# A change to a kernel

A Trainium2 kernel in raw Bass. Each change is traced through the code before it is run; then its result is given, and at the end why.

## The inputs

From the reference program:

~~~python
kernel_name = 'mk_macaron_d1_jaxref_r8_01b902'
~~~

The reference program's inputs, by name, type and shape:

~~~text
L0_attn_x: float32 [1, 1024, 256]
L0_attn_ln1_g: float32 [256]
L0_attn_ln1_b: float32 [256]
L0_attn_ln2_g: float32 [256]
L0_attn_ln2_b: float32 [256]
L0_attn_tm_g: float32 [256]
L0_attn_tm_b: float32 [256]
L0_attn_time_decay: float32 [256]
L0_attn_time_first: float32 [256]
L0_attn_Wk: float32 [256, 256]
L0_attn_Wv: float32 [256, 256]
L0_attn_Wr: float32 [256, 256]
L0_attn_Wo: float32 [256, 256]
L0_attn_bo: float32 [256]
L0_attn_cm_g: float32 [256]
L0_attn_cm_b: float32 [256]
L0_attn_Wck: float32 [256, 1024]
L0_attn_Wcv: float32 [1024, 256]
L0_attn_Wcr: float32 [256, 256]
L0_ffn_norm1_w: float32 [256]
L0_ffn_norm2_w: float32 [256]
L0_ffn_wq: float32 [256, 2048]
L0_ffn_wk: float32 [256, 512]
L0_ffn_wv: float32 [256, 512]
L0_ffn_wo: float32 [2048, 256]
L0_ffn_gate_w: float32 [256, 8]
L0_ffn_w1: float32 [8, 256, 512]
L0_ffn_w3: float32 [8, 256, 512]
L0_ffn_w2: float32 [8, 512, 256]
~~~

## The kernel

This version passes the check below. Parts that the changes do not touch are left out, as marked.

~~~python
from contextlib import ExitStack
import numpy as np
import concourse.bass as bass
from concourse import mybir
F32 = mybir.dt.float32
F32R = mybir.dt.float32r
BF16 = mybir.dt.bfloat16
F16 = mybir.dt.float16
I32 = mybir.dt.int32
U32 = mybir.dt.uint32
ALU = mybir.AluOpType
ACT = mybir.ActivationFunctionType
AX = mybir.AxisListType
P = 128
T, D = 1024, 256
NT, DC = T // P, D // P
HEADS, KVH, HD = 16, 4, 128
REP = HEADS // KVH
E, F = 8, 512
FC = F // P
TOPK = 2
NS = (TOPK * T + E * (P - 1)) // P
RI = 1024
IC = RI // P
HALF = 512
SCALE = float(1.0 / np.sqrt(HD))
# ... lines 27 to 30 left out
RES = 0
TURNS = NT * (NT + 1) // 2
# ... lines 33 to 43 stand in the diff
    add("Pool", ("wo_split", 0, 0), 4.4, 0)
    for i in range(NT + (EARLY if more else 0)):
        for hd in range(REP if i >= EARLY else 0):
# ... lines 47 to 55 left out
        for j in range(i + 1):
            at = i + j / (i + 1)
# ... lines 58 to 67 left out
        for k in range(2):
            add("PE", ("out", i, k), 0.64, i + 1.3 + 0.2 * k, ("attn_low", i, 0), ("added", i, k - 1), ("out", i - 1, 1),
                ("wo_split", 0, 0))
            add("DVE", ("added", i, k), 0.95 if more or not k else 1.4, i + 1.3 + 0.2 * k, ("out", i, k), ("added", i, k - 1), ("added", i - 1, 1))
# ... lines 72 to 84 stand in the diff
        if step[:2] == ("scores", NT):
# ... lines 86 to 92 stand in the diff
        best = None
        for step, (engine, us, at, before) in steps.items():
# ... lines 95 to 101 stand in the diff
                    continue
                start = max([start] + [done[x] + 0.12 for x in left])
            rank = (max(start, free_at[engine] + SLACK[engine]), at, start)
            if best is None or rank < best[0]:
                best = (rank, start, step)
        _, start, step = best
# ... lines 108 to 114 stand in the diff
DUE = {"q1": -0.182, "q1_each": 0.383, "q0": 3.086, "q0_each": 0.322, "scores": -1.558, "max": 2.133, "exp": -0.895,
       "turn": -0.582, "high": 0.85, "low": 0.822, "values": 1.425, "attn_high": -0.768, "attn_low": 0.788,
       "out": -0.274, "added": 2.599, "project": -0.001, "crossed": 2.06, "straight": -2.935, "rotated": 0.513}
SLACK = {"PE": 0.15, "ACT": 0.05, "DVE": 0.15, "Pool": 0}
# ... lines 119 to 156 stand in the diff
C_SPARE = C_CHOICE + TOPK * NT
C_PLACE = C_SPARE + NS
C_ALL = C_PLACE + P
CHOICES = TOPK * NT
def constants():
# ... lines 162 to 165 left out
    ident = np.eye(P, dtype=np.float32)
    r = np.arange(P)
    mask = np.where(r[None, :] <= r[:, None], 0.0, -BIG).astype(np.float32)
    before = (r[:, None] < r[None, :]).astype(np.float32)
    small = np.zeros((P, C_ALL), np.float32)
    e = np.arange(E)
    small[:, C_KEY:C_KEY + E] = E - e
    small[:, C_THR:C_THR + E * E] = np.tile(np.where(e == 0, -1, P * e), E)
# ... lines 174 to 186 left out
def macaron(nc, a, out, scratch):
    rows_dram, y_dram, xsave_dram = scratch
    with ExitStack() as ctx:
        def sb(name, shape, dt=F32, c=ctx):
            return c.enter_context(nc.sbuf_tensor(name, shape, dt))
        def sem(name):
            return ctx.enter_context(nc.semaphore(name))
        ps = ctx.enter_context(nc.psum_tensor("ps", [P, 8, 512], F32))
# ... lines 195 to 207 left out
        probs = sb("probs", [P, 2, REP, T])
        flat = probs[:].rearrange("p a b t -> p (a b t)")
# ... lines 210 to 212 left out
        square = sb("square", [P, 3, P])
        ident = square[:, 0, :]
        square16 = sb("square16", [P, 3, P], BF16)
        ones16 = sb("ones16", [P, P], BF16)
        ones = sb("ones", [P, P])
        small = sb("small", [P, C_ALL])
        cols = sb("cols", [P, 2, 8])
        gate = sb("gate", [P, DC, E])
        place16 = sb("place16", [P, P], F16)
# ... lines 222 to 230 left out
        with ExitStack() as phase:
            tokT = sb("tokT", [P, 2, DC, T], F32R, c=phase)
            keysT = sb("keysT", [P, 2, T], F32R, c=phase)
            values = sb("values", [P, 2, NT, KVH * HD], F32R, c=phase)
            queriesT = sb("queriesT", [P, 2, REP, T], F32R, c=phase)
            straight = sb("straight", [P, 2, HALF], c=phase)
            crossed = sb("crossed", [P, 2, HALF], c=phase)
            probsT = sb("probsT", [P, 3, 2, REP * P], F32R, c=phase)
            attnT = sb("attnT", [P, 2, 2, REP * P], F32R, c=phase)
            w_in = sb("w_in", [P, DC, REP * HD + HD], c=phase)
# ... lines 241 to 248 stand in the diff
            w3 = experts[:, :, DC * F:2 * DC * F].rearrange("p e (c n) -> p e c n", c=DC)
            w2 = experts[:, :, 2 * DC * F:].rearrange("p e (c n) -> p e c n", c=FC)
# ... lines 251 to 260 left out
            first = sb("first", [P, E], c=phase)
# ... lines 262 to 284 left out
        with ExitStack() as phase:
# ... lines 286 to 291 left out
            rg = sb("rg", [P, 2, HALF], c=phase)
            ck_parts = sb("ck_parts", [P, 2, DC, RI], F32R, c=phase)
            cv_parts = sb("cv_parts", [P, 2, IC, D], F32R, c=phase)
            cr_parts = sb("cr_parts", [P, 2, DC, D], F32R, c=phase)
# ... lines 296 to 308 stand in the diff
            "tokT_high scores_ready max_ready exp_done rowinv_ready pool_step "
            "turn_done probsT_high probsT_low pv_done attnT_high attnT_low squared out_ps out_added xT_clear "
# ... lines 311 to 324 left out
        x_dram = a["L0_attn_x"].rearrange("a (t p) d -> p (a t) d", p=P)
# ... lines 326 to 332 left out
        wo_d = a["L0_ffn_wo"].rearrange("(g r p) d -> p g r d", p=P, g=KVH)
        def chunks(name):
            return a[name].rearrange("(c p) n -> p c n", p=P)
# ... lines 336 to 356 stand in the diff
                    return straight4[:, n % 4, :], crossed4[:, n % 4, :]
                return straight[:, n % 2, :], crossed[:, n % 2, :]
# ... lines 359 to 373 stand in the diff
                    with nc.allow_non_contiguous_dma(reason="256 single features"):
                        sp.dma_start(cols[:, :, n], column(name)).then_inc(S["cols_in"], 16)
                sp.dma_start(rope[:], a["c_rope"].rearrange("p (k t) -> p k t", k=2)).then_inc(S["consts_in"], 16)
                sp.dma_start(small[:], a["c_small"]).then_inc(S["consts_in"], 16)
                sp.dma_start(gate[:], chunks("L0_ffn_gate_w")).then_inc(S["consts_in"], 16)
            def load_expert(e):
                sp.dma_start(w1[:, e], a["L0_ffn_w1"][e].rearrange("(c p) n -> p c n", p=P)).then_inc(expert_in[e], 16)
                sp.dma_start(w3[:, e], a["L0_ffn_w3"][e].rearrange("(c p) n -> p c n", p=P)).then_inc(expert_in[e], 16)
                sp.dma_start(w2[:, e], a["L0_ffn_w2"][e].rearrange("(c p) n -> p c n", p=P)).then_inc(expert_in[e], 16)
            def attention_weights(f):
                def load(g, first=False):
# ... lines 385 to 390 stand in the diff
                        load_constants()
                    sp.dma_start(wo_in[:], wo_d[:, bass.ds(g, 1), :, :]).then_inc(S["wo_in"], 16)
                if f == 0:
                    load(0, True)
                else:
                    sp.wait_ge(S["ck_split_low"], 3)
                    sp.wait_ge(S["r_done"], NT // 2)
                    sp.wait_ge(S["u_done"], 1)
                    load(0)
                    sp.wait_ge(S["x_final"], 1)
                    sp.dma_start(xsave, x).then_inc(S["saved"], 16)
                for g in range(1, KVH):
                    sp.wait_ge(S["w_split"], 2 * (f * KVH + g))
                    sp.wait_ge(S["wo_split"], 2 * (f * KVH + g))
                    load(g)
            def moe(f):
# ... lines 407 to 420 left out
                if f == 0:
# ... lines 422 to 424 left out
                    for tile, src in ((Wv, "L0_attn_Wv"), (Wr, "L0_attn_Wr"), (Wo, "L0_attn_Wo"),
                                      (Wck, "L0_attn_Wck"), (Wcv, "L0_attn_Wcv"), (Wcr, "L0_attn_Wcr")):
                        sp.dma_start(tile[:], chunks(src)).then_inc(S["rwkv_in"], 16)
            attention_weights(0)
            moe(0)
            sp.wait_ge(S["turned"], 3 * NT)
            sp.dma_start(leftv, a["c_left"]).then_inc(S["left_in"], 16)
            attention_weights(1)
            sp.wait_ge(S["saved"], 16)
            moe(1)
            for n in range(NT // 2):
                sp.wait_ge(S["x_sum"], NT + 2 * n + 2)
                sp.dma_start(out_dram[:, 2 * n:2 * n + 2, :], x[:, 2 * n:2 * n + 2, :]).then_inc(S["stored"], 16)
# ... lines 438 to 445 stand in the diff
                pool.tensor_tensor(dst[:, 0], src, one, ALU.mult).then_inc(S[signal], 1)
                pool.wait_ge(S[signal], 2 * g_n + 1)
                pool.tensor_tensor(dst[:, 1], src, dst[:, 0].bitcast(F32), ALU.subtract).then_inc(S[signal], 1)
            def group(f, g, order):
                grp = Group(f, g, order)
                for what, i, k in order["Pool"]:
                    if what == "wo_split":
                        continue
                    if what == "w_split":
                        pool.wait_ge(S["projected_qk"], grp.qk_n(("q1", REP - 1)) + 1)
                        split(grp.gg + 1, w_qkv, w_in[:], "qkv_in", 32, "w_split")
                        continue
                    _, half, dst = qk_place(i, k)
                    n, (direct, across) = grp.qk_n((i, k)), grp.terms((i, k))
                    if what == "qk_low":
                        pool.wait_ge(S["qk_high"], len(_first) * f + grp.qk[i, k] + 1)
                        if grp.qk[i, k] or f:
                            pool.wait_ge(S["qk_ready"], n)
                        pool.tensor_tensor(dst[:, 1], direct, dst[:, 0].bitcast(F32), ALU.subtract
                                           ).then_inc(S["qk_ready"], 1)
                        continue
                    pool.wait_ge(S["cross_ready"], n + 1)
                    if what == "times_sines":
                        pool.tensor_tensor(across, across, rope[:, 1, half * HALF:(half + 1) * HALF], ALU.mult
                                           ).then_inc(S["sines_in"], 1)
                        continue
                    r = n - len(_first) * (f + 1)
                    pool.tensor_tensor(across, across, rope[:, 1, half * HALF:(half + 1) * HALF], ALU.mult
                                       ).then_inc(S["rotated"], 1)
                    pool.wait_ge(S["rotated"], 3 * r + 1)
                    pool.wait_ge(S["straight_ready"], n + 1)
                    pool.tensor_tensor(dst[:, 0], direct, across, ALU.add).then_inc(S["rotated"], 1)
                    pool.wait_ge(S["rotated"], 3 * r + 2)
# ... lines 479 to 485 stand in the diff
                pool.wait_ge(S["w_split"], 2 * KVH * f + 1)
                pool.tensor_tensor(w_qkv[:, 1], w_in[:], w_qkv[:, 0].bitcast(F32), ALU.subtract).then_inc(S["w_split"], 1)
            def value_weights(f):
                pool.wait_ge(S["wv_high"], f + 1)
                pool.tensor_tensor(w_v[:, 1], wv_in[:], w_v[:, 0].bitcast(F32), ALU.subtract).then_inc(S["wv_low"], 1)
            def attention(f):
# ... lines 492 to 501 stand in the diff
                par = tau % 2
# ... lines 503 to 529 left out
            def rwkv():
# ... lines 531 to 540 left out
                for t in range(NT):
                    place = slice(1 + t * P, 1 + (t + 1) * P)
# ... lines 543 to 553 left out
        def _(act):
# ... lines 555 to 559 left out
            def group(f, g, order):
                grp = Group(f, g, order)
                gg = grp.gg
# ... lines 563 to 569 stand in the diff
                        elif order is not FIRST:
                            act.wait_ge(S["qk_ready"], n - 1)
                        act.activation(across[0:64, :], ps[64:128, 2 * s, :], ACT.Copy, scale=scale)
                        act.activation(across[64:128, :], ps[0:64, 2 * s, :], ACT.Copy, scale=scale
                                       ).then_inc(S["cross_ready"], 1)
                    if what == "qk_high":
                        (direct, _), (_, _, dst) = grp.terms((i, k)), qk_place(i, k)
                        act.wait_ge(S["qk_sum"], len(_first) * f + grp.qk[i, k] + 1)
# ... lines 578 to 584 stand in the diff
                        act.wait_ge(S["max_ready"], n + 1)
                        act.activation(probs[:, i % 2, k, 0:w],
                                       ps[:, 2 * slot_n:2 * slot_n + 2, :].rearrange("p b n -> p (b n)")[:, 0:w], ACT.Exp,
                                       bias=negmax[:, m:m + 1], accum_out=rowsum[:, r:r + 1]).then_inc(S["exp_done"], 1)
                    if what == "high":
                        m = turns_before(i) + k
                        act.wait_ge(S["turn_done"], TURNS * gg + m + 1)
                        act.activation(probsT[:, m % 3, 0, :], ps[:, 4 + m % 2, :], ACT.Copy).then_inc(S["probsT_high"], 1)
                    if what == "attn_high":
                        act.wait_ge(S["pv_done"], NT * gg + i + 1)
                        act.activation(attnT[:, i % 2, 0, :], ps[:, 6 + i % 2, :], ACT.Copy).then_inc(S["attnT_high"], 1)
            def first_weights(f):
                act.wait_ge(S["qkv_in"], 32 * (KVH * f + 1))
                act.activation(w_qkv[:, 0], w_in[:], ACT.Copy).then_inc(S["w_split"], 1)
            def value_weights(f):
# ... lines 600 to 623 stand in the diff
                par = tau % 2
                if tau >= 2:
                    act.wait_ge(S["up_done"], NS * f + tau - 1)
                block = slice(k * DC * F, (k + 1) * DC * F)
                act.activation(parts13[:, par, 0, block], experts[:, bass.ds(e, 1), block], ACT.Copy
                               ).then_inc(S["w13_high"], 1)
            def take_xs(f, tau):
                par = tau % 2
                act.wait_ge(S["xs_turned"], NS * f + tau + 1)
                for c in range(DC):
                    last = act.activation(xsT[:, par, 0, c, :], ps[:, 4 + par, c * P:(c + 1) * P], ACT.Copy,
                                          scale=cols[:, c, N2:N2 + 1])
# ... lines 636 to 653 left out
            def moe(f):
                sqrt()
                u0 = NT * (TURN_OF[f] + 1)
                for n in range(2):
                    half = slice(n * NT // 2, (n + 1) * NT // 2)
# ... lines 659 to 686 left out
            def rwkv():
# ... lines 688 to 692 left out
                for n in range(4):
# ... lines 694 to 696 left out
                    act.activation(decay[:], leftv[:, th * HALF:(th + 1) * HALF], ACT.Exp,
                                   scale=cols[:, hc, TD:TD + 1]).then_inc(S["decay_done"], 1)
                    if n < 3:
                        parts, weights = ((ck_parts, Wck), (cv_parts, Wcv), (cr_parts, Wcr))[n]
# ... lines 701 to 713 left out
                for t in range(NT):
                    place = slice(1 + t * P, 1 + (t + 1) * P)
                    act.wait_ge(S["xT_ready"], 3 * NT + t + 1)
                    act.activation(xT_parts[:, 0, :, place], xT[:, :, place], ACT.Copy).then_inc(S["xT_high"], 1)
                for th in range(2):
                    if th:
                        first_weights(1)
                    for ic in range(IC + 1):
# ... lines 722 to 727 left out
                        if ic:
# ... lines 729 to 732 left out
                            act.activation(kT_high[:, ic - 1, :], relu[:, n % 4, :], ACT.Copy).then_inc(S["kT_high"], 1)
                    for t in range(4):
                        n = th * 4 + t
                        act.wait_ge(S["cv_done"], n + 1)
# ... lines 737 to 742 stand in the diff
            rwkv()
# ... lines 744 to 747 left out
        def _(dve):
            steps = [0]
            def link(ins):
                steps[0] += 1
                ins.then_inc(S["dve_step"], 1)
                dve.wait_ge(S["dve_step"], steps[0])
            n_std = [0]
            n_turn = [0]
# ... lines 756 to 777 left out
            def take_turned(gain, bias=None):
                u0 = NT * n_turn[0]
                n_turn[0] += 1
                for t in range(NT):
                    dve.wait_ge(S["turned"], u0 + t + 1)
                    src = ps[:, 4 + t % 4, 0:D].rearrange("p (c n) -> p c n", c=DC)
                    for c in range(DC):
                        dst = xT[:, c, 1 + t * P:1 + (t + 1) * P]
                        g = cols[:, c, gain:gain + 1]
                        if bias is None:
                            last = dve.tensor_scalar(dst, src[:, c, :], g, None, ALU.mult)
                        else:
                            last = dve.tensor_scalar(dst, src[:, c, :], g, cols[:, c, bias:bias + 1], ALU.mult, ALU.add)
# ... lines 791 to 802 stand in the diff
                two_norms(EPS, EPS)
                for t in range(NT):
# ... lines 805 to 825 stand in the diff
            def group(f, g, order):
                grp = Group(f, g, order)
                gg = grp.gg
                for what, i, k in order["DVE"]:
                    if what == "straight":
                        n, (direct, _), s = grp.qk_n((i, k)), grp.terms((i, k)), grp.slot(("project", i, k))
                        _, half, _ = qk_place(i, k)
                        dve.wait_ge(S["cross_ready"], n + 1)
# ... lines 834 to 840 stand in the diff
                        n, (direct, across) = grp.qk_n((i, k)), grp.terms((i, k))
                        dve.wait_ge(S["sines_in"], len(_first) * f + grp.qk[i, k] + 1)
                        dve.wait_ge(S["straight_ready"], n + 1)
                        dve.tensor_tensor(direct, direct, across, ALU.add).then_inc(S["qk_sum"], 1)
                    if what == "qk_low":
                        n, (direct, _), (_, _, dst) = grp.qk_n((i, k)), grp.terms((i, k)), qk_place(i, k)
                        dve.wait_ge(S["qk_high"], len(_first) * f + grp.qk[i, k] + 1)
                        dve.wait_ge(S["qk_ready"], n)
                        dve.tensor_tensor(dst[:, 1], direct, dst[:, 0].bitcast(F32), ALU.subtract
# ... lines 850 to 856 stand in the diff
                        dve.wait_ge(S["scores_ready"], softmax_n(gg, i, k) + 1)
                        dve.tensor_reduce(negmax[:, m:m + 1], ps[:, s:s + 2, :].rearrange("p b n -> p (b n)")[:, 0:w],
                                          AX.X, ALU.max, negate=True).then_inc(S["max_ready"], 1)
                    if what == "low":
                        m = turns_before(i) + k
                        dve.wait_ge(S["probsT_high"], TURNS * gg + m + 1)
                        dve.tensor_tensor(probsT[:, m % 3, 1, :], ps[:, 4 + m % 2, :], probsT[:, m % 3, 0, :].bitcast(F32),
                                          ALU.subtract).then_inc(S["probsT_low"], 1)
                    if what == "attn_low":
                        m = (i % 4) * REP
                        dve.wait_ge(S["attnT_high"], NT * gg + i + 1)
                        dve.tensor_tensor(attnT[:, i % 2, 1, :], ps[:, 6 + i % 2, :], attnT[:, i % 2, 0, :].bitcast(F32),
                                          ALU.subtract).then_inc(S["attnT_low"], 1)
# ... lines 870 to 968 left out
            def base(f, t):
                dve.wait_ge(S["x_back"], 16 * (f + 1))
                dve.scalar_tensor_tensor(out=h[:, t, :], in0=h[:, t, :], scalar=0.5, in1=x[:, t, :],
                                         op0=ALU.mult, op1=ALU.add).then_inc(S["base_ready"], 1)
            def moe(f):
                dve.wait_ge(S["squared"], NT * (f + 1))
                dve.tensor_scalar(var[:, 0, :], var[:, 1, :], EPS, None, ALU.add).then_inc(S["var_ready"], 1)
                rstds()
# ... lines 977 to 982 stand in the diff
                for tau in range(2):
# ... lines 984 to 1098 left out
            attention(1)
            moe(1)
# ... lines 1101 to 1107 stand in the diff
                if t >= 4:
                    pe.wait_ge(S["xT_ready"], u0 + t - 3)
                for c in range(DC):
                    last = pe.transpose(ps[:, 4 + t % 4, c * P:(c + 1) * P], src[:, t, c * P:(c + 1) * P], ident)
                last.then_inc(S["turned"], 1)
            def turn_tokens():
                for t in range(NT):
                    turn_token(t, y)
                n_turn[0] += 1
# ... lines 1117 to 1126 stand in the diff
                pe.matmul(dst, lhsT[0], rhs[0], start=start, stop=False)
                pe.matmul(dst, lhsT[1], rhs[0], start=False, stop=False)
                return pe.matmul(dst, lhsT[0], rhs[1], start=False, stop=stop)
            def parts(tensor, *index):
                index += (slice(None),) * (len(tensor.shape) - 2 - len(index))
                return [tensor[(slice(None), part) + index] for part in range(2)]
            def group(f, g, order):
                grp = Group(f, g, order)
                gg = grp.gg
# ... lines 1136 to 1168 stand in the diff
                        i %= NT
                        w = (i + 1) * P
                        q = parts(queriesT, k, slice(i * P, (i + 1) * P))
# ... lines 1172 to 1175 left out
                        last = pe.matmul(ps[:, 2 * s + i // 4, (i % 4) * P:(i % 4 + 1) * P], square16[:, 0, :], square16[:, 1, :],
                                         start=False, stop=True)
                        last.then_inc(S["scores_ready"], 1)
# ... lines 1179 to 1185 stand in the diff
                            pe.wait_ge(S["probsT_low"], TURNS * gg + m - 1)
                        for hd in range(REP):
                            last = pe.transpose(ps[:, 4 + m % 2, hd * P:(hd + 1) * P],
                                                probs[:, i % 2, hd, k * P:(k + 1) * P], ident)
                        last.then_inc(S["turn_done"], 1)
# ... lines 1191 to 1196 stand in the diff
                        last = products(ps[:, 6 + i % 2, :], parts(values, k, slice(g * HD, (g + 1) * HD)), [probsT[:, m % 3, 0], probsT[:, m % 3, 1]],
                                        k == 0, k == i)
                        if k == i:
                            last.then_inc(S["pv_done"], 1)
                    if what == "out":
                        if k == 0:
                            if i == 0:
                                pe.wait_ge(S["wo_split"], 2 * (gg + 1))
                            pe.wait_ge(S["attnT_low"], NT * gg + i + 1)
                        else:
                            pe.wait_ge(S["out_added"], REP * (NT * gg + i) + 2)
# ... lines 1208 to 1233 left out
            def down(f, tau):
# ... lines 1235 to 1240 left out
                for c in range(FC):
                    place = slice(2 * DC * F + c * D, 2 * DC * F + (c + 1) * D)
# ... lines 1243 to 1284 left out
            def rwkv():
# ... lines 1286 to 1316 left out
                for th in range(2):
# ... lines 1318 to 1331 left out
                    for t in range(4):
                        n = th * 4 + t
                        for ic in range(IC):
                            place = slice(t * P, (t + 1) * P)
# ... lines 1336 to 1366 left out
~~~

## The check

Each version is built for the chip and then run in the instruction-level simulator with its race detector on. The run must end, and the outputs must be finite and agree with the reference within bounds. A version can fail by a data race, a semaphore race, a deadlock, NaN or inf, wrong values, a read of memory that it has not written, or a refusal by the build. The simulator fills memory that was never written with NaN and refuses most reads of bytes that still belong to an earlier tile.

## Change 1, to the kernel above

~~~diff
--- before.py
+++ after.py
@@ -33,11 +33,12 @@
 SOFT = NT * REP
 def turns_before(i):
     return i * (i + 1) // 2
-def group_order(more):
+def group_order(more, opening=False):
     steps = {}
     def add(engine, step, us, place, *before):
         steps[step] = (engine, us, place + DUE.get(step[0], 0.0), [x for x in before if x in steps])
-    blocks = [("q1", k, DUE["q1"] + DUE["q1_each"] * k) for k in range(REP)]
+    blocks = [("kk", 1, DUE["q1"] - DUE["q1_each"])] if opening else []
+    blocks += [("q1", k, DUE["q1"] + DUE["q1_each"] * k) for k in range(REP)]
     if more:
         blocks += [("q0", k, DUE["q0"] + DUE["q0_each"] * k) for k in range(REP)] + [("k", 0, 6.9), ("k", 1, 7.1)]
     later = []
@@ -72,13 +73,20 @@
     for n, (w, k, at) in enumerate(blocks):
         before = [(what, *blocks[n - 1][:2]) for what in ("project", "crossed", "straight", "rotated")] if n else [None] * 4
         two = [(what, *blocks[n - 2][:2]) for what in ("rotated",)] if n > 1 else [None]
-        free = {"q1": None, "q0": ("scores", 3, REP - 1), "k": ("scores", NT - 1, REP - 1)}[w]
-        add("PE", ("project", w, k), 1.28, at, before[0], free, ("w_split", 0, 0) if w != "q1" else None)
+        free = {"kk": None, "q1": None, "q0": ("scores", 3, REP - 1), "k": ("scores", NT - 1, REP - 1)}[w]
+        add("PE", ("project", w, k), 1.28, at, before[0], free, ("w_split", 0, 0) if w in ("q0", "k") else None)
         add("ACT", ("crossed", w, k), 1.1, at, ("project", w, k), before[1], two[0])
         add("DVE", ("straight", w, k), 0.66, at, ("crossed", w, k), before[2])
         add("Pool", ("rotated", w, k), 4.6, at, ("crossed", w, k), ("straight", w, k), before[3])
         if (w, k) == ("q1", REP - 1) and more:
             add("Pool", ("w_split", 0, 0), 7.0, at + 0.1, ("project", w, k), ("rotated", w, k))
+    if opening:
+        for t in range(4, NT):
+            add("PE", ("v", t, 0), 1.39, t - 2.5, ("v", t - 1, 0))
+            add("ACT", ("v_high", t, 0), 0.6, t - 2.4, ("v", t, 0), ("v_high", t - 1, 0))
+            add("DVE", ("v_low", t, 0), 0.69, t - 2.3, ("v_high", t, 0), ("v_low", t - 1, 0))
+            for i in range(t, NT):
+                later.append((("values", i, t), ("v_low", t, 0)))
     for step in steps:
         if step[0] == "scores" and step[1] == 4:
             later.append((step, ("rotated", "q1", step[2])))
@@ -86,7 +94,7 @@
             later += [(step, ("rotated", "q0", hd)) for hd in range(REP)] + [(step, ("rotated", "k", 0))]
     for step, before in later:
         steps[step][3].append(before)
-    leaves = {"scores": ["exp"], "project": ["straight"]}
+    leaves = {"scores": ["exp"], "project": ["straight"], "v": ["v_low"]}
     free_at = dict.fromkeys(("PE", "ACT", "DVE", "Pool"), 0.0)
     done, orders, slots = {}, {e: [] for e in free_at}, []
     while len(done) < len(steps):
@@ -95,7 +103,7 @@
             if step in done or any(x not in done for x in before):
                 continue
             start = max([free_at[engine]] + [done[x] + (0.12 if steps[x][0] != engine else 0.07 * (engine != "PE")) for x in before])
-            if step[0] in ("scores", "project") and len(slots) >= 2:
+            if step[0] in leaves and len(slots) >= 2:
                 user = slots[-2]
                 left = [(what, *user[1:]) for what in leaves[user[0]]]
                 if any(x not in done for x in left):
@@ -108,7 +116,7 @@
         engine, us, _, _ = steps[step]
         done[step] = free_at[engine] = start + us
         orders[engine].append(step)
-        if step[0] in ("scores", "project"):
+        if step[0] in leaves:
             slots.append(step)
     return orders, max(done.values())
 EARLY = 2
@@ -119,38 +127,39 @@
 def slot_users(order):
     found, n, last = {}, 0, [None, None]
     for step in order["PE"]:
-        if step[0] in ("scores", "project"):
+        if step[0] in ("scores", "project") or step[0] == "v" and step[1] >= 4:
             found[step] = (n % 2, last[n % 2])
             last[n % 2] = step
             n += 1
     return found, last
-_first = [("k", 0), ("q0", 0), ("q0", 1), ("q0", 2), ("q0", 3), ("k", 1)]
-def staggered(*lags):
-    return [(what, *_first[n - lag]) for n in range(len(_first) + max(lag for _, lag in lags))
-            for what, lag in lags if 0 <= n - lag < len(_first)]
-def _softmaxes(what):
-    return [(what, i, hd) for i in range(EARLY) for hd in range(REP)]
-def on_pool(step):
-    return _first.index(step[1:]) % 3 == 0
-def beside(steps, *others):
-    extra = dict(others)
-    return [x for step in steps for x in (step, *extra.get(step, ()))]
-_v = [("v", t, 0) for t in range(NT)]
-_v_high = [("v_high", t, 0) for t in range(NT)]
-_v_low = [("v_low", t, 0) for t in range(NT)]
-FIRST = {
-    "PE": beside([("project", *b) for b in _first] + _softmaxes("scores"),
-                 *((("project", *_first[2 + n]), [_v[n]]) for n in range(4)),
-                 *((("scores", 0, hd), [_v[4 + hd]]) for hd in range(REP))),
-    "ACT": beside(staggered(("crossed", 0), ("qk_high", 2)) + _v_high[0:2] + _softmaxes("exp"),
-                  *((("exp", 0, hd), [_v_high[2 + hd]]) for hd in range(REP)),
-                  (("exp", 1, 0), [_v_high[6]]), (("exp", 1, 1), [_v_high[7]])),
-    "DVE": [step for step in staggered(("straight", 0), ("qk_sum", 1), ("qk_low", 2)) if step[0] != "qk_low" or not on_pool(step)]
-           + beside(_v_low[0:1] + _softmaxes("max"),
-                    *((("max", 0, hd), [_v_low[1 + hd]]) for hd in range(REP)),
-                    *((("max", 1, hd), [_v_low[5 + hd]]) for hd in range(3))),
-    "Pool": [step for step in staggered(("times_sines", 0), ("qk_low", 2)) if step[0] != "qk_low" or on_pool(step)],
-}
+_first = [("k", 0)] + [("q0", k) for k in range(REP)]
+def on_pool(n):
+    return n % 3 == 0
+def opening():
+    pe, act, dve, pool = [], [], [], []
+    blocks, early = len(_first), len(_first) + REP
+    for n in range(blocks):
+        pe += [("project", *_first[n])]
+        if n >= 2:
+            pe += [("v", n - 2, 0)]
+    for k in range(REP):
+        pe += [("scores", i, k) for i in range(EARLY)]
+        if k == 0:
+            pe += [("v", 3, 0)]
+    for n in range(early):
+        act += [("crossed", *_first[n])] if n < blocks else []
+        act += [("qk_high", *_first[n - 2])] if 0 <= n - 2 < blocks else []
+        act += [("exp", i, n - 4) for i in range(EARLY) if 0 <= n - 4 < REP]
+        act += [("v_high", n - 5, 0)] if 0 <= n - 5 < 4 else []
+        dve += [("straight", *_first[n])] if n < blocks else []
+        dve += [("qk_sum", *_first[n - 1])] if 0 <= n - 1 < blocks else []
+        dve += [("qk_low", *_first[n - 2])] if 0 <= n - 2 < blocks and not on_pool(n - 2) else []
+        dve += [("max", i, n - 4) for i in range(EARLY) if 0 <= n - 4 < REP]
+        dve += [("v_low", n - 5, 0)] if 0 <= n - 5 < 4 else []
+        pool += [("times_sines", *_first[n])] if n < blocks else []
+        pool += [("qk_low", *_first[n - 2])] if 0 <= n - 2 < blocks and on_pool(n - 2) else []
+    return {"PE": pe, "ACT": act, "DVE": dve, "Pool": pool}
+FIRST = opening()
 C_KEY, C_THR, C_BEFORE, C_SLOT = 0, 8, 72, 136
 C_TOKEN = C_SLOT + NS * E
 C_CHOICE = C_TOKEN + NT
@@ -241,8 +250,8 @@
             w_qkv = sb("w_qkv", [P, 2, DC, REP * HD + HD], F32R, c=phase)
             wo_in = sb("wo_in", [P, REP, D], c=phase)
             w_o = sb("w_o", [P, 2, REP, D], F32R, c=phase)
+            w_v = sb("w_v", [P, 2, DC, KVH * HD], F32R, c=phase)
         wv_in = straight
-        w_v = queriesT[:, 1, :, HALF:T].rearrange("p (k c) n -> p k c n", k=2)
         with ExitStack() as phase:
             experts = sb("experts", [P, E, 3 * DC * F], c=phase)
             w1 = experts[:, :, 0:DC * F].rearrange("p e (c n) -> p e c n", c=DC)
@@ -296,13 +305,13 @@
             xT_parts = sb("xT_parts", [P, 2, DC, 1 + T], F32R, c=phase)
         relu = mixT[:].rearrange("p c (k n) -> p (c k) n", k=2)
         second = mixT[:].rearrange("p c (t d) -> p (c t) d", d=D)
-        crossed4 = flat[:, 0:NT * D].rearrange("p (k n) -> p k n", k=4)
-        straight4 = flat[:, NT * D:2 * NT * D].rearrange("p (k n) -> p k n", k=4)
+        crossed4 = probs[:, 0, :, EARLY * P:EARLY * P + HALF]
+        straight4 = probs[:, 1, :, EARLY * P:EARLY * P + HALF]
         leftv = flat[:, NT * D:NT * D + T]
         N1, N2, TMG, TMB, CMG, CMB, TF, TD = range(8)
         S = {}
         for name in (
-            "square_in consts_in x_in cols_in qkv_in wo_in rwkv_in left_in saved x_back stored "
+            "square_in consts_in x_in x_in_last cols_in qkv_in wo_in rwkv_in left_in saved x_back stored "
             "h_ready owner_ready dve_step consts_ready var_ready std_ready y_ready turned xT_ready "
             "w_split wo_split projected_qk v_done_ps wv_in wv_high wv_low cross_ready straight_ready rotated qk_ready v_high v_low "
             "sines_in qk_sum qk_high "
@@ -336,21 +345,26 @@
         def column(name):
             return a[name].rearrange("(c p) -> p c", p=P)
         def softmax_n(gg, i, hd):
+            if gg % KVH == 0 and i < EARLY:
+                return gg * SOFT + (hd * EARLY + i if hd < REP else EARLY * REP)
             return gg * SOFT + i * REP + hd
         ORDERS = {more: group_order(more)[0] for more in (True, False)}
+        SECOND = group_order(True, opening=True)[0]
         TURN_OF = [0, 4]
         class Group:
             def __init__(self, f, g, order):
                 self.gg = f * KVH + g
                 self.users, self.last = slot_users(order)
                 self.first = first = order is FIRST
-                self.qk0 = 10 * KVH * f + (0 if first else 6 + 10 * g)
+                self.qk0 = 10 * KVH * f + (0 if first else len(_first) + 10 * g + (1 if g else 0))
                 self.qk = {}
                 for step in order["PE"]:
                     if step[0] == "project":
                         self.qk[step[1:]] = len(self.qk)
             def slot(self, step):
                 return self.users[step][0]
+            def v_bank(self, t):
+                return 4 + t if self.first else 2 * self.slot(("v", t, 0))
             def terms(self, block):
                 n = self.qk[block]
                 if self.first:
@@ -359,15 +373,15 @@
             def qk_n(self, block):
                 return self.qk0 + self.qk[block]
         def qk_place(what, k):
-            if what == "k":
+            if what in ("k", "kk"):
                 return REP * HD, k, keysT[:, :, k * HALF:(k + 1) * HALF]
             half = int(what[1])
             return k * HD, half, queriesT[:, :, k, half * HALF:(half + 1) * HALF]
         block = ctx.enter_context(nc.Block())
         @block.sync
         def _(sp):
-            sp.dma_start(x, x_dram).then_inc(S["x_in"], 16)
-            sp.dma_start(square[:], a["c_square"].rearrange("p (k n) -> p k n", k=3)).then_inc(S["square_in"], 16)
+            sp.dma_start(x[:, 0:4, :], x_dram[:, 0:4, :]).then_inc(S["x_in"], 16)
+            sp.dma_start(x[:, 4:NT, :], x_dram[:, 4:NT, :]).then_inc(S["x_in_last"], 16)
             def load_constants():
                 for n, name in enumerate(("L0_ffn_norm1_w", "L0_ffn_norm2_w", "L0_attn_tm_g", "L0_attn_tm_b",
                                           "L0_attn_cm_g", "L0_attn_cm_b", "L0_attn_time_first", "L0_attn_time_decay")):
@@ -385,6 +399,8 @@
                     gg = f * KVH + g
                     sp.dma_start(w_in[:, :, 0:REP * HD], wq_d[:, :, bass.ds(g, 1), :]).then_inc(S["qkv_in"], 16)
                     sp.dma_start(w_in[:, :, REP * HD:], wk_d[:, :, bass.ds(g, 1), :]).then_inc(S["qkv_in"], 16)
+                    if first:
+                        sp.dma_start(square[:], a["c_square"].rearrange("p (k n) -> p k n", k=3)).then_inc(S["square_in"], 16)
                     if g == 0:
                         sp.dma_start(wv_in[:], wv_d).then_inc(S["wv_in"], 16)
                     if first:
@@ -438,8 +454,6 @@
             sp.wait_ge(S["stored"], 16 * (NT // 2))
         @block.gpsimd
         def _(pool):
-            pool.wait_ge(S["consts_ready"], 1)
-            pool.wait_ge(S["consts_in"], 16 * 3)
             def split(g_n, dst, src, arrived, need, signal):
                 pool.wait_ge(S[arrived], need * (g_n + 1))
                 one = ones[:, 0:1].rearrange("p (a b) -> p a b", a=1).broadcast_to([P, src.shape[1], src.shape[2]])
@@ -479,7 +493,7 @@
                     pool.tensor_tensor(direct, direct, across, ALU.add).then_inc(S["rotated"], 1)
                     pool.wait_ge(S["rotated"], 3 * r + 3)
                     pool.tensor_tensor(dst[:, 1], direct, dst[:, 0].bitcast(F32), ALU.subtract).then_inc(S["qk_ready"], 1)
-                if order is ORDERS[True]:
+                if order is SECOND or order is ORDERS[True]:
                     pool.wait_ge(S["out_ps"], 2 * NT * (grp.gg + 1))
                     split(grp.gg + 1, w_o, wo_in[:], "wo_in", 16, "wo_split")
             def first_weights(f):
@@ -492,10 +506,15 @@
                 if f == 0:
                     first_weights(f)
                 value_weights(f)
+                if f == 0:
+                    pool.wait_ge(S["consts_in"], 16 * 3)
                 group(f, 0, FIRST)
                 if f == 0:
+                    pool.wait_ge(S["qk_ready"], len(_first))
+                    pool.wait_ge(S["consts_ready"], 1)
                     split(f * KVH, w_o, wo_in[:], "wo_in", 16, "wo_split")
-                for g in range(KVH - 1):
+                group(f, 0, SECOND)
+                for g in range(1, KVH - 1):
                     group(f, g, ORDERS[True])
                 group(f, KVH - 1, ORDERS[False])
             def gather(f, tau):
@@ -563,7 +582,7 @@
                 for what, i, k in order["ACT"]:
                     if what == "crossed":
                         n, (_, across), s = grp.qk_n((i, k)), grp.terms((i, k)), grp.slot(("project", i, k))
-                        scale = SCALE if i == "k" else 1.0
+                        scale = SCALE if i in ("k", "kk") else 1.0
                         act.wait_ge(S["projected_qk"], n + 1)
                         if order is FIRST and grp.qk[i, k] >= 4:
                             act.wait_ge(S["qk_sum"], len(_first) * f + grp.qk[i, k] - 3)
@@ -578,7 +597,7 @@
                         act.activation(dst[:, 0], direct, ACT.Copy).then_inc(S["qk_high"], 1)
                     if what == "v_high":
                         act.wait_ge(S["v_done_ps"], NT * f + i + 1)
-                        act.activation(values[:, 0, i, :], ps[:, 4 + i % 4, :], ACT.Copy).then_inc(S["v_high"], 1)
+                        act.activation(values[:, 0, i, :], ps[:, grp.v_bank(i), :], ACT.Copy).then_inc(S["v_high"], 1)
                     if what == "exp":
                         n, w, slot_n = softmax_n(gg, i, k), (i % NT + 1) * P, grp.slot(("scores", i, k))
                         m, r = (i % 2) * REP + k, (i % 4) * REP + k
@@ -600,24 +619,22 @@
                 act.wait_ge(S["wv_in"], 16 * (f + 1))
                 act.activation(w_v[:, 0], wv_in[:], ACT.Copy).then_inc(S["wv_high"], 1)
             def attention(f):
-                if f == 0:
-                    first_weights(f)
                 for t in range(NT):
                     act.wait_ge(S["h_ready"], NT * f + t + 1)
                     act.activation(y[:, t, :], h[:, t, :], ACT.Copy, scale=rstd[:, 1, t:t + 1]).then_inc(S["y_ready"], 1)
-                value_weights(f)
                 if f == 0:
                     act.wait_ge(S["cols_in"], 16 * 8)
-                for t in range(NT):
-                    act.wait_ge(S["turned"], NT * TURN_OF[f] + t + 1)
+                for half in range(2):
+                    act.wait_ge(S["turned"], NT * TURN_OF[f] + 4 * half + 4)
                     for c in range(DC):
-                        last = act.activation(tokT[:, 0, c, t * P:(t + 1) * P], ps[:, 4 + t % 4, c * P:(c + 1) * P],
-                                              ACT.Copy, scale=cols[:, c, N1:N1 + 1])
-                    last.then_inc(S["tokT_high"], 1)
+                        act.activation(tokT[:, 0, c, half * HALF:(half + 1) * HALF], ps[:, 4 + 2 * half + c, :], ACT.Copy,
+                                       scale=cols[:, c, N1:N1 + 1]).then_inc(S["tokT_high"], 1)
+                value_weights(f)
                 if f:
                     act.wait_ge(S["saved"], 16)
                 group(f, 0, FIRST)
-                for g in range(KVH - 1):
+                group(f, 0, SECOND)
+                for g in range(1, KVH - 1):
                     group(f, g, ORDERS[True])
                 group(f, KVH - 1, ORDERS[False])
             def split_up(f, tau, k, e):
@@ -737,6 +754,7 @@
                         if n >= 2:
                             act.wait_ge(S["cv_used"], n - 1)
                         act.activation(rg[:, n % 2, 0:D], ps[:, 4 + n % 4, D:2 * D], ACT.Sigmoid).then_inc(S["cv_sig"], 1)
+            first_weights(0)
             sqrt(2)
             attention(0)
             moe(0)
@@ -791,12 +809,10 @@
                     last.then_inc(S["xT_ready"], 1)
             dve.memset(ones[:], 1.0)
             link(dve.memset(ones16[:], 1.0))
-            dve.wait_ge(S["square_in"], 16)
-            dve.tensor_copy(square16[:], square[:]).then_inc(S["consts_ready"], 1)
-            dve.wait_ge(S["x_in"], 16)
             def attention(f):
                 if f == 0:
                     for t in range(NT):
+                        dve.wait_ge(S["x_in" if t < 4 else "x_in_last"], 16)
                         last = dve.bn_stats(stats[:, t, :], x[:, t, :])
                     link(last)
                 aggregate()
@@ -805,21 +821,22 @@
                     dve.tensor_scalar(h[:, t, :], x[:, t, :], meanvar[:, t, 0:1], rstd[:, 0, t:t + 1],
                                       ALU.subtract, ALU.mult).then_inc(S["h_ready"], 1)
                 if f == 0:
+                    dve.wait_ge(S["square_in"], 16)
+                    dve.tensor_copy(square16[:], square[:]).then_inc(S["consts_ready"], 1)
                     dve.wait_ge(S["cols_in"], 16 * 8)
+                n_turn[0] += 1
+                for half in range(2):
+                    place = slice(half * HALF, (half + 1) * HALF)
+                    for c in range(DC):
+                        dve.wait_ge(S["tokT_high"], 4 * f + 2 * half + c + 1)
+                        dve.scalar_tensor_tensor(
+                            out=tokT[:, 1, c, place], in0=ps[:, 4 + 2 * half + c, :], scalar=cols[:, c, N1:N1 + 1],
+                            in1=tokT[:, 0, c, place].bitcast(F32), op0=ALU.mult, op1=ALU.subtract).then_inc(S["xT_ready"], 2)
+                if f == 0:
                     dve.wait_ge(S["consts_in"], 16 * 3)
-                    dve.tensor_copy(place16[:], small[:, C_PLACE:C_PLACE + P])
-                u0 = NT * n_turn[0]
-                n_turn[0] += 1
-                for t in range(NT):
-                    dve.wait_ge(S["tokT_high"], NT * f + t + 1)
-                    for c in range(DC):
-                        place = slice(t * P, (t + 1) * P)
-                        last = dve.scalar_tensor_tensor(
-                            out=tokT[:, 1, c, place], in0=ps[:, 4 + t % 4, c * P:(c + 1) * P], scalar=cols[:, c, N1:N1 + 1],
-                            in1=tokT[:, 0, c, place].bitcast(F32), op0=ALU.mult, op1=ALU.subtract)
-                    last.then_inc(S["xT_ready"], 1)
                 group(f, 0, FIRST)
-                for g in range(KVH - 1):
+                group(f, 0, SECOND)
+                for g in range(1, KVH - 1):
                     group(f, g, ORDERS[True])
                 group(f, KVH - 1, ORDERS[False])
                 dve.wait_ge(S["out_added"], REP * NT * KVH * (f + 1))
@@ -834,7 +851,7 @@
                         if order is FIRST and grp.qk[i, k] >= 4:
                             dve.wait_ge(S["qk_ready"], n - 3)
                         dve.scalar_tensor_tensor(out=direct, in0=ps[:, 2 * s, :],
-                                                 scalar=SCALE if i == "k" else 1.0,
+                                                 scalar=SCALE if i in ("k", "kk") else 1.0,
                                                  in1=rope[:, 0, half * HALF:(half + 1) * HALF],
                                                  op0=ALU.mult, op1=ALU.mult).then_inc(S["straight_ready"], 1)
                     if what == "qk_sum":
@@ -850,7 +867,7 @@
                                           ).then_inc(S["qk_ready"], 1)
                     if what == "v_low":
                         dve.wait_ge(S["v_high"], NT * f + i + 1)
-                        dve.tensor_tensor(values[:, 1, i, :], ps[:, 4 + i % 4, :], values[:, 0, i, :].bitcast(F32), ALU.subtract
+                        dve.tensor_tensor(values[:, 1, i, :], ps[:, grp.v_bank(i), :], values[:, 0, i, :].bitcast(F32), ALU.subtract
                                           ).then_inc(S["v_low"], 1)
                     if what == "max":
                         s, w, m = 2 * grp.slot(("scores", i, k)), (i % NT + 1) * P, (i % 2) * REP + k
@@ -977,6 +994,8 @@
                 for t in range(NT):
                     dve.tensor_scalar(rows_out[:, t, :], h[:, t, :], rstd[:, 0, t:t + 1], None, ALU.mult
                                       ).then_inc(S["y_ready"], 1)
+                if f == 0:
+                    dve.tensor_copy(place16[:], small[:, C_PLACE:C_PLACE + P])
                 take_turned(N2)
                 route(f)
                 dve.wait_ge(S["owner_ready"], f + 1)
@@ -1101,7 +1120,7 @@
         @block.tensor
         def _(pe):
             n_turn = [0]
-            pe.wait_ge(S["consts_ready"], 1)
+            pe.wait_ge(S["square_in"], 16)
             def turn_token(t, src):
                 u0 = NT * n_turn[0]
                 pe.wait_ge(S["y_ready"], u0 + t + 1)
@@ -1117,10 +1136,17 @@
             def tokens(c, t):
                 return xT[:, c, 1 + t * P:1 + (t + 1) * P]
             def attention(f):
-                turn_tokens()
-                pe.wait_ge(S["xT_ready"], NT * n_turn[0])
+                for t in range(NT):
+                    pe.wait_ge(S["y_ready"], NT * n_turn[0] + t + 1)
+                    for c in range(DC):
+                        last = pe.transpose(ps[:, 4 + 2 * (t // 4) + c, (t % 4) * P:(t % 4 + 1) * P], y[:, t, c * P:(c + 1) * P],
+                                            ident)
+                    last.then_inc(S["turned"], 1)
+                pe.wait_ge(S["xT_ready"], NT * n_turn[0] + 4)
+                n_turn[0] += 1
                 group(f, 0, FIRST)
-                for g in range(KVH - 1):
+                group(f, 0, SECOND)
+                for g in range(1, KVH - 1):
                     group(f, g, ORDERS[True])
                 group(f, KVH - 1, ORDERS[False])
             def products(dst, lhsT, rhs, start, stop):
@@ -1136,33 +1162,36 @@
                 every = slice(None)
                 for step in order["PE"]:
                     what, i, k = step
-                    if what in ("scores", "project"):
+                    if step in grp.users:
                         (s, user), of = grp.users[step], grp
                         if user is None and order is not FIRST:
-                            of = Group(f, 0, FIRST) if g == 0 else Group(f, g - 1, ORDERS[True])
+                            of = Group(f, 0, FIRST) if g == 0 else Group(f, g - 1, SECOND if g == 1 else ORDERS[True])
                             user = of.last[s]
                         if user is not None and user[0] == "scores":
                             pe.wait_ge(S["exp_done"], softmax_n(of.gg, user[1], user[2]) + 1)
+                        elif user is not None and user[0] == "v":
+                            pe.wait_ge(S["v_low"], NT * f + user[1] + 1)
                         elif user is not None:
                             pe.wait_ge(S["straight_ready"], of.qk_n(user[1:]) + 1)
                     if what == "v":
                         if i == 0:
                             pe.wait_ge(S["wv_low"], f + 1)
-                        if i >= 4:
-                            pe.wait_ge(S["v_low"], NT * f + i - 3)
+                            pe.wait_ge(S["xT_ready"], NT * n_turn[0])
                         for c in range(DC):
-                            last = products(ps[:, 4 + i % 4, :], parts(tokT, c, slice(i * P, (i + 1) * P)), parts(w_v, c),
+                            last = products(ps[:, grp.v_bank(i), :], parts(tokT, c, slice(i * P, (i + 1) * P)), parts(w_v, c),
                                             c == 0, c == DC - 1)
                         last.then_inc(S["v_done_ps"], 1)
                     if what == "project":
-                        pe.wait_ge(S["w_split"], 2 * (gg + (1 if i == "q1" or order is FIRST else 2)))
+                        pe.wait_ge(S["w_split"], 2 * (gg + (1 if i in ("q1", "kk") or order is FIRST else 2)))
                         col, half, _ = qk_place(i, k)
                         for c in range(DC):
                             last = products(ps[:, 2 * s, :], parts(w_qkv, c, slice(col, col + HD)),
                                             parts(tokT, c, slice(half * HALF, (half + 1) * HALF)), c == 0, c == DC - 1)
                         last.then_inc(S["projected_qk"], 1)
                     if what == "scores":
-                        if i % NT == 0 and k == 0:
+                        if order is FIRST and i == 0:
+                            pe.wait_ge(S["qk_ready"], 10 * gg + k + 2)
+                        elif i % NT == 0 and k == 0 and order is not FIRST:
                             pe.wait_ge(S["qk_ready"], 10 * (gg + i // NT) + 5)
                         if i == 4:
                             pe.wait_ge(S["qk_ready"], 10 * gg + 6 + k + 1)
@@ -1179,7 +1208,7 @@
                     if what == "turn":
                         m = turns_before(i) + k
                         if m == 0 and g == 0:
-                            pe.wait_ge(S["v_low"], NT * (f + 1))
+                            pe.wait_ge(S["v_low"], NT * f + 4)
                         if k == 0:
                             pe.wait_ge(S["exp_done"], softmax_n(gg, i, REP))
                         if m >= 2:
@@ -1191,6 +1220,8 @@
                     if what == "values":
                         m = turns_before(i) + k
                         pe.wait_ge(S["probsT_low"], TURNS * gg + m + 1)
+                        if g == 0 and k == i and i >= 4:
+                            pe.wait_ge(S["v_low"], NT * f + i + 1)
                         if k == 0:
                             if i >= 2:
                                 pe.wait_ge(S["out_added"], REP * (NT * gg + i - 1))
~~~

### Trace

1. The diff, hunk by hunk.
- `group_order`: parameter `opening`, block `("kk", 1)`, steps `v`, `v_high`, `v_low` for t 4..7, and `v` added to `leaves`.
- `slot_users` counts v 4..7. `_first` shrinks from 6 to 5 blocks, and `FIRST` is built by a loop.
- `w_v` gets its own tensor. `crossed4` and `straight4` move to columns 256..767 of `probs[:, 0]` and `probs[:, 1]`.
- New semaphore `x_in_last`. `softmax_n`, `qk0`, `v_bank` and `SECOND` change or appear.
- SP: x in two loads, and `square` after the first weights.
- Pool: opening waits moved. ACT: `first_weights(0)` before `sqrt(2)`, tokT by halves.
- DVE: square16 copy and place16 copy moved, tokT low by halves with increments of 2.
- PE: first wait is `square_in`, transposes go to banks 4..7 by half, new waits in scores, turn, values and v.

2. Space. `w_v` is 2*2*512*4 = 8192 bytes per partition. Phase one: 16384+8192+32768+32768+4096+4096+12288+8192+5120+10240+4096+8192+8192 = 154624. With `probs` 32768 and the printed small tensors 5436 it is 192828. If `rope` and `h` hold 8192 each, 209212. The Trainium skill's SBUF page leaves about 208 KiB, so about 3,600 bytes remain for unprinted tensors. Those lines are left out, so the total cannot be closed. Nothing printed exceeds the limit.

3. Counts of blocks. FIRST has 5; SECOND has kk, q1 x4, q0 x4, k x2 = 11; groups 1 and 2 have 10 each; group 3 has 4. The sum is 40, matching `10 * KVH * f`. `qk0` is 0, 5, 16, 26, 36, and consecutive. The scores wait for row 8 in SECOND is `10*1+5` = 15: k0 is n = 14, so 15 is exact. Row 4 waits 7+k: q1 k is n = 6+k, exact. In group 1, q1 k is n = 16+k and the wait is 17+k. In `rotated`, r = n-5(f+1): at f=1 the first is 45-10 = 35, and f=0 made 35 such blocks.

4. Can FIRST deadlock? PE: P0 P1 P2 v0 P3 v1 P4 v2 S00 S10 v3 S01 S11 and so on. S00 takes slot 1 after P3, S10 slot 0 after P4. S00 waits `qk_ready` 2: low 0 is on Pool (trip n=2), low 1 on DVE (n=3), both before `max` at n=4. S01 waits qk_ready 3 and exp_done 1. DVE's low 2 comes at n=4, before max(0,1) at n=5, and ACT's exp(0,0) is at n=4. S02 waits 4: Pool low 3 needs qk_high 4, issued by ACT at n=5. S03 waits 5: DVE low 4 is at n=6, before max(0,3) at n=7. v_high 0..3 stand at n=5..8 on ACT, and v3 on PE precedes S01. No cycle.

5. Does the new softmax numbering match? PE, DVE and ACT all go (0,hd),(1,hd), so hd*2+i is the real order. `softmax_n(gg, i, REP)` gives 8 for rows 0 and 1, so all early exps are done. Row 2 is 8+hd. Row 8 of group 0 is 32+hd, equal to row 0 of group 1, since gg%4 is then 1. At gg=4 the base is 128, also the end of gg=3.

6. Can early exps destroy `straight4` or `crossed4`? Rows 0 and 1 write at most columns 0..255. Row 2 in SECOND writes up to 383, but PE passed S03 with `qk_ready` 5, so every direct and across is spent before scores row 2, max and exp. Reuse inside FIRST at block 4: crossed waits `qk_sum` 1 and straight waits `qk_ready` 1. Whatever else lives in `probs[:, 1]` has its alias line left out. At f=1 ACT waits `saved` before its first crossed, and DVE straight waits `cross_ready`; DVE's reads of x and PE's transposes precede the projections. This closes for x and y.

7. PSUM. Transposes go to bank 4+2*(t//4)+c: tokens 0..3 in 4 and 5, tokens 4..7 in 6 and 7. ACT reads half 0 only at `turned` 4, by when PE writes only 6 and 7. DVE reads a bank only after that bank's `tokT_high`, 4f+2*half+c+1, so ACT and DVE never share it. v0 writes bank 4 after `xT_ready` 8, when all four banks are drained. v0..3 use banks 4..7 once each, and the first turn waits `v_low` 4. v4..7 use bank 0 or 2 through slots, whose next user waits `v_low` t+1. ACT and DVE use the same `v_bank`.

8. xT_ready: four increments of 2 give 8 = NT, so later totals hold. PE waits +4 for half 0, and k0 and q0 read only half 0; kk and v4 come after the wait for 8. Is an increment of 2 accepted? The Trainium skill's overview says compute semaphores increment by 1, while nothing printed shows the builder refusing another value. This stays an open risk, not a finding.

9. Semaphore race on `qk_ready` between DVE low 4 and Pool's first SECOND block? At f=0 Pool waits 5. At f=1 it does not, but Pool needs `cross_ready` for kk, which follows PE's project after S03 passed 45. Ordered.

10. The removed `consts_ready` wait on PE: who orders `square16`? The copy on DVE precedes the tokT work that raises `xT_ready`, which PE waits on. Completion on strict-FIFO DVE carries the earlier copy, as the Trainium skill's PSUM page describes that queue. `ident` comes from the DMA, and `square_in` 16 is its full count. Pool uses `ones` first in the wo split, after `consts_ready`; its rope reads follow `consts_in` 48.

11. x by halves: DVE waits `x_in` for t<4 and `x_in_last` for the rest, before bn_stats and h. One DMA per semaphore, so 16 means landed.

12. `w_v` and `wv_in`. ACT writes high after the tokens, Pool low after `wv_high`, PE reads after `wv_low`. `straight`, which is `wv_in`, is written first in SECOND, after DVE's v_low waits, which follow PE's v and thus Pool's read. At f=1 the memory under `w_v` may have served the rwkv phase; `turned` at 4*NT+8 implies h_ready and y_ready, hence DVE's and PE's earlier work is over.

13. SECOND's engine lists. They come from one simulation that respects the slot leaves, so the waits on straight, exp and v_low follow it. The first two slot users look back to FIRST's S03 and S13; group 1 looks back to SECOND. `values` (i,i) for i>=4 waits v_low i+1, and values (5,4) follows (4,4) on PE. Pool's `w_split` waits for q1 3, which is behind kk, so the key weights are not overwritten early.

14. place16 is copied in moe before `take_turned`, long after `consts_in`. The read of it is in left-out lines, and route comes later on DVE.

15. Weighing: no printed line leads to a fault. The riskiest new access is the early row-2 exp over `crossed4`, closed by `pe.wait_ge(S["qk_ready"], 10 * gg + k + 2)` at k=3. The residual risks are the tight 8192 bytes and the increment of 2. The forecast is a pass.

Verdict before the run: it passes the check (chance of passing: 77 in 100).

### Result

The version failed with a data race.

~~~text
RaceCondition: Single-core race (core 0)
WRITE(crossed) without proper synchronization with prior op READ(crossed) which is Pool instruction #61, but this WRITE is only synchronized with Pool instructions through #58.
Prior Instruction I-339 :  PL TensorTensor wait:S[rotated]>=32 out=[dt.float32@straight_set:[[1024, 128], [1, 512]]] in=[dt.float32@straight_set:[[1024, 128], [1, 512]], dt.float32@crossed_set:[[1024, 128], [1, 512]]] op=AluOpType.add  update:S[rotated]++1
Current Instruction I-1670 : ACT Activation wait:S[qk_ready]>=15 out=[dt.float32@crossed_set:[[1024, 64], [1, 512]]] in=[dt.float32@ps_set+263168:[[4096, 64], [1, 512]], 0, 1, 0] func=ActivationFunctionType.Copy 
~~~

## Why change 1 failed

Another version passed the same check. Against the failing version:

~~~diff
--- before.py
+++ after.py
@@ -369,7 +369,8 @@
                 n = self.qk[block]
                 if self.first:
                     return straight4[:, n % 4, :], crossed4[:, n % 4, :]
-                return straight[:, n % 2, :], crossed[:, n % 2, :]
+                r = self.qk0 - len(_first) * (self.gg // KVH + 1) + n
+                return straight[:, r % 2, :], crossed[:, r % 2, :]
             def qk_n(self, block):
                 return self.qk0 + self.qk[block]
         def qk_place(what, k):
~~~

`terms` picks the half of `straight` and `crossed` by the block's number within its own group: `crossed[:, n % 2, :]` with `n = self.qk[block]`. The guard on ACT, `act.wait_ge(S["qk_ready"], n - 1)`, uses the running number `qk_n`, so it frees only the block two before. The two agree only while every such group but the last has an even number of blocks. Before the change each of those had 10. `("kk", 1)` makes `SECOND` 11.

`SECOND` holds running blocks 5 to 15. Block 15 is local 10, half 0. Group 1 starts with block 16, local 0, also half 0. ACT waits only for `qk_ready` >= 15, the number in the message, which covers blocks 0 to 14. Pool's I-339 waits `rotated` >= 32, which is 3r + 2 with r = 10: block 15's `direct + across`, still reading `crossed` half 0.

The repair derives the half from `r = self.qk0 - len(_first) * (self.gg // KVH + 1) + n`. Block 15 gives 10, block 16 gives 11, so the halves alternate across groups and the old waits fit. This cures the fault. A chip could be harmed too: the Trainium skill's architecture page says engines run independently unless a semaphore orders them, so ACT may overwrite terms Pool still needs. No chip run shows it.

The trace in hindsight. Step 3 counted "SECOND has kk, q1 x4, q0 x4, k x2 = 11" and called the numbering consecutive, but tested only semaphore targets. It never carried the odd count into `return straight[:, n % 2, :], crossed[:, n % 2, :]`, printed beside the diff's own edit of `Group`. It was assumed that consecutive running numbers also mean alternating buffers. Setting block 15 (local 10) beside block 16 (local 0), with ACT's `n - 1` = 15, shows the clash before any run.

Step 6 checked reuse only for the four slots inside FIRST, and step 13 checked PSUM slots at the border between `SECOND` and group 1 but not the SBUF pair. Step 15 therefore wrongly said that no printed line leads to a fault, and named the row-2 `exp` as riskiest.

The open risks of steps 2 and 8 are settled for this checker: the build went through and the other version passed with the same `w_v` and the same increments of 2.

To carry over. When a change gives a group an odd number of blocks, compute the buffer index of the last block of that group and the first of the next, and compare it with what the running-count wait frees; a parity taken from a per-group index and a wait taken from a global index that frees only the block two before agree at that border only after an even group.
